# A change to a kernel

A Trainium2 kernel in raw Bass. Each change is traced through the code before it is run; then its result is given, and at the end why.

## The inputs

From the reference program:

~~~python
kernel_name = 'mk_vit_tower_cls_d2_tok_img1024_r4_85823e'
~~~

The reference program's inputs, by name, type and shape:

~~~text
x: float32 [8, 256, 64, 2]
cls_tok: float32 [1, 1, 256]
L0_tok_log_dt: float32 [256]
L0_tok_inv_A_real: float32 [256, 64]
L0_tok_A_imag: float32 [256, 64]
L0_tok_B_ri: float32 [256, 64, 2]
L0_attn_W_qkv: float32 [256, 768]
L0_attn_b_qkv: float32 [768]
L0_attn_W_proj: float32 [256, 256]
L0_attn_b_proj: float32 [256]
L0_ffn_Wr: float32 [256, 8]
L0_ffn_W1: float32 [8, 256, 384]
L0_ffn_W2: float32 [8, 384, 256]
L0_ffn_W3: float32 [8, 256, 384]
L1_attn_in_proj_w: float32 [768, 256]
L1_attn_in_proj_b: float32 [768]
L1_attn_out_proj_w: float32 [256, 256]
L1_attn_out_proj_b: float32 [256]
L1_attn_Qp_w: float32 [64, 256]
L1_attn_Qp_b: float32 [64]
L1_attn_Kp_w: float32 [64, 256]
L1_attn_Kp_b: float32 [64]
L1_attn_Vp_w: float32 [256, 256]
L1_attn_Vp_b: float32 [256]
L1_attn_lam: float32 []
L1_attn_ff1_w: float32 [1024, 256]
L1_attn_ff1_b: float32 [1024]
L1_attn_ff2_w: float32 [256, 1024]
L1_attn_ff2_b: float32 [256]
L1_attn_ln1_g: float32 [256]
L1_attn_ln1_b: float32 [256]
L1_attn_ln2_g: float32 [256]
L1_attn_ln2_b: float32 [256]
L1_ffn_w_gate: float32 [704, 256]
L1_ffn_w_up: float32 [704, 256]
L1_ffn_w_down: float32 [256, 704]
~~~

## The kernel

This version passes the check below. Parts that the changes do not touch are left out, as marked.

~~~python
import math
from contextlib import ExitStack
import concourse.bass as bass
from concourse import mybir
ALU = mybir.AluOpType
ACT = mybir.ActivationFunctionType
AX = mybir.AxisListType
F32 = mybir.dt.float32
I32 = mybir.dt.int32
U32 = mybir.dt.uint32
ds = bass.ds
P = 128
BATCH = 8
HID = 256
SEQ = 256
NST = 64
TOK = HID + 1
# ... lines 18 to 24 left out
        self.base, self.before, self.n = 0, 0, 0
    def begin(self):
        self.before, self.n = self.base + self.n, 0
# ... lines 28 to 50 left out
def bc(ap, axis, count):
    ap = ap.unsqueeze(axis)
# ... lines 53 to 78 left out
def tokenizer(nc, mem, io, loads, sem, sb, pb):
# ... lines 80 to 101 left out
    QB = sb("tk_qb", [P, 2, 2, HB, NB])
    KT = sb("tk_k", [P, BATCH * NA, HH])
    ps = pb("tk_ps", [P, 8, 512])
# ... lines 105 to 122 left out
    with nc.Block() as block:
# ... lines 124 to 146 left out
        def _(act):
            cp = nc.scalar.activation
            act.wait_ge(g_im, 1)
            cp(GP[:, 1], G[:, 1], ACT.Copy).then_inc(g_ps, 1)
            act.wait_ge(g_re, 1)
            cp(G[:, 0], GP[:, 0], ACT.Copy).then_inc(g_sb, 1)
            act.wait_ge(g_sb, 1)
            def first_step(k, p):
                cp(U[:, p].rearrange("p r h (c a) -> p r h c a", c=BATCH)[:, :, :, :, 0],
                   G[:, :, :, ds(k * HB, HB)].rearrange("p q c h -> p q h c"), ACT.Copy).then_inc(u_act, 1)
            def block_powers(k, p):
                cp(QB[:, p, :, :, :], Q[:, :, ds(k * HB, HB), :], ACT.Copy).then_inc(q_block, 1)
            def take(k, p):
                act.wait_ge(k_ps, k + 1)
                cp(KT[:, :, ds(k * HB // 2, HB // 2)].rearrange("p n i -> p i n"),
                   ps[:, p, :].rearrange("p (i n) -> p i n", n=BATCH * NA), ACT.Copy).then_inc(k_sb, 1)
# ... lines 163 to 175 left out
            for g in range(1, 8, 2):
                act.wait_ge(t_ps, g + 1)
                cp(*placed(g), ACT.Copy).then_inc(t_sb, 1)
# ... lines 179 to 260 left out
        def _(dve):
# ... lines 262 to 287 left out
            def grow(m, j, lo, n, parts):
                hs = slice(lo, lo + n)
# ... lines 290 to 359 left out
        def _(pe):
            def products(k, p, first):
# ... lines 362 to 369 left out
                for i in range(HB // 2):
                    for r in range(2):
                        for j in range(2):
                            for q in range(2):
                                rows = slice(q * NST, (q + 1) * NST)
                                outs = slice((2 * j + q) * NB, (2 * j + q + 1) * NB)
# ... lines 376 to 387 left out
            for g in range(BATCH):
                for a in range(NA):
                    for j in range(2):
                        half = slice(j * HH, (j + 1) * HH)
# ... lines 392 to 397 left out
def reciprocal_deviation(nc, pool, mem, s, ranges=(slice(0, TILES),)):
# ... lines 399 to 406 left out
def shift(nc, pool, mem, s, ranges=(slice(0, TILES),)):
# ... lines 408 to 445 left out
def banded_attention(nc, mem, w, loads, sem, sb, pb):
# ... lines 447 to 457 left out
    S = sb("ba_s", [P, 2, 2, TOK])
# ... lines 459 to 473 left out
    ps = pb("ba_ps", [P, 8, 512])
    XB, QB, KB, VB, CB, YB = 0, 1, 3, 5, 6, 7
    names = ("xn_ready", "x_ps", "xt_ready", "xc_ready", "q_ps", "k_ps", "qk_sb", "v_ps", "v_sb", "s_ps",
             "s_sb", "max_ready", "e_ready", "pt_ps", "pt_sb", "o_ps", "on_ready", "ot_ps", "ot_sb", "y_ps", "y_free",
# ... lines 478 to 481 left out
    FIRST, REST = (slice(0, 2), slice(CLS, TILES)), (slice(2, CLS),)
    with nc.Block() as block:
# ... lines 484 to 489 left out
        def _(pool):
# ... lines 491 to 523 left out
            reciprocal_deviation(nc, pool, mem, s, (slice(0, CLS),))
        @block.scalar
        def _(act):
            act.wait_ge(z["xct_ps"], 1)
            nc.scalar.activation(xTc[:, :, :], ps[:, YB, 0:KC * BATCH].rearrange("p (k b) -> p k b", k=KC),
                                 ACT.Copy).then_inc(z["xct_sb"], 1)
            def queries(u, p):
                act.wait_ge(z["x_ps"], u + 1)
                nc.scalar.activation(xT[:, p, :, 1:TOK], ps[:, XB, :].rearrange("p (k t) -> p k t", k=KC),
                                     ACT.Copy).then_inc(z["xt_ready"], 1)
# ... lines 534 to 544 left out
            def probs(u):
                act.wait_ge(z["pt_ps"], u + 1)
                nc.scalar.activation(pt[:, :, :], ps[:, KB, :].rearrange("p (c q) -> p c q", c=2), ACT.Copy
                                     ).then_inc(z["pt_sb"], 1)
            def turned_out(u):
                act.wait_ge(z["ot_ps"], u + 1)
                nc.scalar.activation(oT[:, :, :], ps[:, KB + 1, :].rearrange("p (m q) -> p m q", m=KC),
                                     ACT.Copy).then_inc(z["ot_sb"], 1)
            def body(u, p, first, more):
                act.wait_ge(z["s_ps"], u + 1)
                nc.scalar.activation(S[:, p], ps[:, QB:QB + 2, 0:TOK], ACT.Copy, scale=SCALE
# ... lines 556 to 563 left out
                for t in range(2):
                    nc.scalar.activation(E[:, p, t, :], S[:, p, t, :], ACT.Exp, bias=nm[:, p, t:t + 1],
                                         accum_out=sums[:, p, t:t + 1]).then_inc(z["e_ready"], 1)
# ... lines 567 to 574 left out
            nc.scalar.activation(S[0:BATCH, 0, 0, :], ps[0:BATCH, CB, 0:TOK], ACT.Copy, scale=SCALE
# ... lines 576 to 581 left out
            nc.scalar.activation(ptm[:, :, :, :].rearrange("p c b m -> p c (b m)")[:, :, 0:(ROWS + 1) * (BATCH - 1) + 1:ROWS + 1],
                                 ps[:, KB, 0:2 * BATCH].rearrange("p (c b) -> p c b", c=2), ACT.Copy
                                 ).then_inc(z["ptm_sb"], 1)
            act.wait_ge(z["oc_ps"], 1)
            nc.scalar.activation(oc[:, :], ps[:, VB, 0:SEQ], ACT.Copy).then_inc(z["oc_sb"], 1)
            act.wait_ge(z["oct_ps"], 1)
            nc.scalar.activation(oTc[:, :, :], ps[:, KB + 1, 0:KC * BATCH].rearrange("p (m b) -> p m b", m=KC),
                                 ACT.Copy).then_inc(z["oct_sb"], 1)
        @block.vector
        def _(dve):
# ... lines 592 to 609 left out
            def values(u):
# ... lines 611 to 614 left out
                tt(vc[:, ds(u, 1), :], ps[:, CB, 0:SEQ], w["bv"][:, :], ALU.add).then_inc(z["v_sb"], 1)
            def output(u, p):
                dve.wait_ge(z["e_ready"], 2 * u + 2)
# ... lines 618 to 693 left out
        def _(pe):
# ... lines 695 to 718 left out
            def values(u, p):
                for t in range(3):
                    for k in range(KC):
                        lhs = (xT[:, p, k, 1 + t * P:1 + (t + 1) * P] if t < 2 else
                               xT[:, p, k, 0:1].broadcast_to([P, P]))
                        last = nc.tensor.matmul(ps[:, VB, t * SEQ:(t + 1) * SEQ] if t < 2 else ps[:, CB, 0:SEQ],
# ... lines 725 to 727 left out
            def turn_probs(u, p):
                pe.wait_ge(z["e_ready"], 2 * u + 2)
# ... lines 730 to 766 left out
            def class_scores(images):
                for b in images:
                    for k in range(KC):
                        last = nc.tensor.matmul(ps[0:BATCH, CB, 0:TOK], qm[:, k, b, :], kT[:, b, k, :],
# ... lines 771 to 851 left out
        last = nc.tensor.matmul(out, lhs[a], rhs[b], start=start and i == 0,
                                stop=stop and i == 2)
# ... lines 854 to 862 left out
def routed_experts(nc, mem, w, d, loads, sem, sb, pb):
# ... lines 864 to 876 left out
    before = sb("ex_before", [P, P])
# ... lines 878 to 916 left out
    ps = pb("ex_ps", [P, 8, 512])
    LB, RB = 4, 3
    GROUPS = ((0, 2), (2, 4), (4, 8), (8, 12), (12, TILES))
    LBANKS = 4
    XB, GB, UB, TB, YB = 0, 2, 4, 6, 7
# ... lines 922 to 930 left out
    with nc.Block() as block:
# ... lines 932 to 959 left out
        def _(pool):
# ... lines 961 to 977 left out
            reciprocal_deviation(nc, pool, mem, s, (slice(CLS, TILES),))
# ... lines 979 to 989 left out
        def _(act):
            cp = nc.scalar.activation
            for u in range(BATCH + 1):
# ... lines 993 to 995 left out
                cols = BATCH if u == BATCH else 2 * P
                cp(xs[:, u % 2, :, 0:cols], ps[:, XB + u % 2, :].rearrange("p (k t) -> p k t", k=KC)[:, :, 0:cols],
                   ACT.Copy).then_inc(z["xs_ready"], 1)
            act.wait_ge(z["d_ready"], 1)
            cp(wt[:, :, :], wt[:, :, :], ACT.Exp).then_inc(z["ex_ready"], 1)
            def turned(t):
# ... lines 1002 to 1004 left out
                cp(xT[:, t % 2], ps[:, XB + t % 2, 0:2 * P].rearrange("p (k t) -> p k t", k=KC), ACT.Copy
                   ).then_inc(z["xt_ready"], 1)
            def result(t):
# ... lines 1008 to 1010 left out
                cp(y[:, t % 3, :], ps[:, YB, 0:SEQ], ACT.Copy).then_inc(z["y_ready"], 1)
# ... lines 1012 to 1023 left out
        def _(dve):
# ... lines 1025 to 1089 left out
            FIRST, REST = slice(0, FULL), slice(FULL, NT)
# ... lines 1091 to 1237 left out
        def _(pe):
            mm = nc.tensor.matmul
# ... lines 1240 to 1250 left out
            def gate(u):
                pe.wait_ge(z["xs_ready"], u + 1)
                g = next(g for g, (lo, hi) in enumerate(GROUPS) if lo <= 2 * u < hi)
                bank, at = LB + g % LBANKS, 2 * u - GROUPS[g][0]
                for t in range(1 if u == BATCH else 2):
                    for k in range(KC):
                        last = mm(ps[:, bank, (at + t) * NE:(at + t + 1) * NE], xs[:, u % 2, k, t * P:(t + 1) * P],
                                  w["wr"][:, k, :], start=(k == 0), stop=(k == KC - 1))
                last.then_inc(z["lg_ps"], 1)
            def ranks(g):
# ... lines 1261 to 1264 left out
                mm(ps[:, RB, lo * NE:hi * NE], before[:, :], sel[:, lo:hi, :].rearrange("p t e -> p (t e)"),
                   start=(g == 0), stop=False, skip_group_check=True)
                for t in range(lo, hi):
                    rest = TILES - t
                    last = mm(ps[:, RB, (t + 1) * NE:T1 * NE], ones[:, :], bc(sel[:, t, :], 1, rest),
# ... lines 1270 to 1288 left out
            def up(t, m, e):
                bank, done = ((GB, "g_ps"), (UB, "u_ps"))[m]
                for k in range(KC):
                    last = mm(ps[:, bank + t % 2, 0:HD], xT[:, t % 2, k, :],
# ... lines 1293 to 1302 left out
            def down(t, e):
# ... lines 1304 to 1306 left out
                for j in range(NJ):
                    last = mm(ps[:, YB, 0:SEQ], hT[:, t % 2, j, :], raw[:, ds(e, 1), 2, j * SEQ:(j + 1) * SEQ],
# ... lines 1309 to 1330 left out
def fused_attention(nc, mem, w, d, loads, sem, sb, pb):
    ident, zt, h = mem["ident"], mem["z"], mem["h"]
    pos_i, share, y_rows = mem["pos_i"], mem["share"], d["y_rows"]
    NH, DH, R, KEEP, FILL = 16, 16, 64, 51, 5
# ... lines 1335 to 1339 left out
    QUADS = NH // 4
    STRIP = 2 * DH
    TOKP = 264
# ... lines 1343 to 1358 left out
    v = sb("fa_v", [P, 2, 2, NH, STRIP])
# ... lines 1360 to 1363 left out
    vblk = sb("fa_vblk", [NH, 2, NH, STRIP])
# ... lines 1365 to 1369 left out
    pcT = sb("fa_pcT", [P, 2, 2, NH])
    eT = sb("fa_eT", [P, 8, 2 * SEQ])
    e0T = sb("fa_e0T", [NH, 2, TOK])
    cx = sb("fa_cx", [P, 2, QUADS, TOKP])
    sm = sb("fa_sm", [P, 33])
    rs = sb("fa_rs", [P, 33])
    rsb = sb("fa_rsb", [P, QUADS, TOKP])
    ccT = sb("fa_ccT", [P, QUADS, BATCH])
    E2 = sb("fa_e2", [P, 2, W5])
    WK = sb("fa_wk", [P, 2, W5])
    s2row = sb("fa_s2row", [1, TOK])
    nm2 = sb("fa_nm2", [P, 2])
    nm2c = sb("fa_nm2c", [BATCH, 1])
    sums2 = sb("fa_sums2", [P, 2])
    sums2c = sb("fa_sums2c", [BATCH, 1])
    top = sb("fa_top", [P, 8])
    rep = sb("fa_rep", [P, 8])
    kept = sb("fa_kept", [P, 2])
    r2 = sb("fa_r2", [P, 2])
    r2c = sb("fa_r2c", [BATCH, 1])
    wT = sb("fa_wT", [P, 2, 2 * P])
    wTc = sb("fa_wTc", [1, 2 * P])
    wcm = sb("fa_wcm", [P, 2, BATCH, BATCH])
    d8 = sb("fa_d8", [BATCH, BATCH])
    sg = sb("fa_sg", [P, 2])
    sbo = sb("fa_sbo", [P, SEQ])
    dm = sb("fa_dm", [P, KC, NH])
    got = sb("fa_got", [P, 2, 2, SEQ])
    late = got[0:BATCH].rearrange("p t a n -> p (t a n)")
    E2c, WKc, s2c = late[:, 0:W5], late[:, W5:2 * W5], late[:, 2 * W5:2 * W5 + TOK]
    at = sb("fa_at", [P, 2, 2], U32)
    bs, av, dev = sb("fa_bs", [P, 2, 6]), sb("fa_av", [P, 2, 2]), sb("fa_dev", [P, 2, 2])
    v2all = qs[:, 0, 0:BATCH * 2 * SEQ].bitcast(F32).rearrange(
# ... lines 1403 to 1415 stand in the diff
    z = {n: sem("fa_" + n, n in ("got_c", "got_in")) for n in names}
    ROUNDS_AT = {0: 2, 2: 2, 3: 2, 4: 2, 5: 2, 6: 1, 7: 2, 8: 1}
    SLOTS = 18
    TURNED_AT = {0: (0,), 1: (1,), 2: (2, 3), 3: (4,), 4: (5,), 5: (6,), 6: (7, 8), 7: (9,), 8: (10,), 9: (11,), 10: (12,),
                 11: (13,), 12: (14,), 13: (15,)}
    HEADS_AT = {10: (0, 1), 11: (2, 3), 12: (4, 5), 13: (6, 7), 14: (8, 9), 15: (10, 11), 16: (12, 13), 17: (14, 15)}
    MAXES_AT = {11: (0, 1), 12: (2, 3), 13: (4, 5), 14: (6, 7), 15: (8, 9), 16: (10, 11), 17: (12, 13, 14, 15)}
    def bank(j):
        return SB + 2 * ((j + 1) % 2 if j < 10 else j % 2)
    def staged(eng, body):
        body(0, 0, True, True, True, True)
        with eng.Fori(0, 2) as i:
            body(2 * i + 1, 1, False, True, True, True)
            body(2 * i + 2, 0, False, True, True, True)
        for u in range(5, BATCH):
            body(u, u % 2, False, u + 1 < BATCH, u + 2 < BATCH, False)
    def slots(strips):
        return strips[:, :, 0:LONG].rearrange("r p (h n) -> r p h n", h=NH)
    def head(j, lo, n):
        return slice(j * TOK + lo, j * TOK + lo + n)
    def group(g):
        return slice(8 * g, 8 * g + 8)
    with nc.Block() as block:
        @block.sync
        def _(sp):
# ... lines 1441 to 1459 left out
            def strips_in(u, p, part, out, read):
                sp.wait_ge(z[out], 64 * (u + 1))
                if u >= 2:
                    sp.wait_ge(z["st_ps"], N * (u - 1))
                if u:
                    sp.wait_ge(z[read], 32 * (part + 1) * u)
                src = d["fa_qk"][part, p].rearrange("a d h n -> a d (h n)")
                if part == 0:
                    for i in range(2):
                        sp.dma_start(qs[2 * DH * i:2 * DH * (i + 1), p, :].bitcast(F32), src.rearrange("a d n -> (a d) n")
                                     ).then_inc(z[read], 16)
                else:
                    for i in range(4):
                        sp.dma_start(ks[DH * i:DH * (i + 1), p, 0:LONG].bitcast(F32), src[i // 2]).then_inc(z[read], 16)
            def max_rows(u, p, g):
                sp.wait_ge(z["mt_taken"], 2 * u + g + 1)
                if not isinstance(u, int) or u >= 2:
                    sp.wait_ge(z["st_ps"], N * (u - 1))
                sp.dma_start(slots(qs)[ROWS:ROWS + 2, p, group(g), 1:TOK].bitcast(F32), mT[:, g, :]).then_inc(z["m_in"], 16)
            def class_scores(u):
                sp.wait_ge(z["s2row_ready"], u + 1)
                row = d["fa_s2c"][u:u + 1, :] if isinstance(u, int) else d["fa_s2c"][ds(u, 1), :]
                sp.dma_start(row, s2row[:, :]).then_inc(z["s2row_out"], 16)
            def values_out(u, p):
                sp.wait_ge(z["v2_taken"], 2 * u + 2)
                dst = d["fa_v2"][u] if isinstance(u, int) else d["fa_v2"][ds(u, 1)].rearrange("o p c n -> (o p) c n")
                sp.dma_start(dst, v2[:, p]).then_inc(z["v2_out"], 16)
            def sums_out(u, p):
                sp.wait_ge(z["clsq_taken"], u + 1)
                sp.wait_ge(z["cx_taken"], QUADS * (u + 1))
                if not isinstance(u, int) or u:
                    sp.wait_ge(z["sm_in"], 16 * u)
                sp.dma_start(d["fa_sum"].rearrange("j (c n) -> j c n", c=QUADS), cx[DH:P:STRIP, p, :, :]).then_inc(z["sm_out"], 16)
            def sums_in(u):
                sp.wait_ge(z["sm_out"], 16 * (u + 1))
                if not isinstance(u, int) or u:
                    sp.wait_ge(z["rs_ready"], u)
                sp.dma_start(sm[:, :], d["fa_sum"].rearrange("j (a b) -> (j a) b", b=33)).then_inc(z["sm_in"], 16)
            def shares_out(u):
                sp.wait_ge(z["rs_ready"], u + 1)
                if not isinstance(u, int) or u:
                    sp.wait_ge(z["rsb_in"], 64 * u)
                sp.dma_start(d["fa_rs"].rearrange("j (a b) -> (j a) b", b=33), rs[:, :]).then_inc(z["rs_out"], 16)
            def shares_in(u):
                sp.wait_ge(z["rs_out"], 16 * (u + 1))
                if not isinstance(u, int) or u:
                    sp.wait_ge(z["cn_ready"], u)
                for j in range(4):
                    sp.dma_start(rsb[STRIP * j:STRIP * (j + 1), :, :].rearrange("p c n -> p (c n)"),
                                 d["fa_rs"][j:j + 1].broadcast_to([STRIP, QUADS * TOKP])).then_inc(z["rsb_in"], 16)
            def all_class_scores():
                sp.wait_ge(z["s2row_out"], 16 * BATCH)
                sp.wait_ge(z["mixed"], BATCH + 1)
                sp.dma_start(s2c[:, :], d["fa_s2c"]).then_inc(z["s2c_in"], 16)
            def all_values():
                sp.wait_ge(z["v2_out"], 16 * BATCH)
                sp.wait_ge(z["st_ps"], N * (BATCH - 1))
# ... lines 1517 to 1560 left out
        def _(pool):
# ... lines 1562 to 1569 left out
            def routed_rows(u):
                if not isinstance(u, int) or u:
                    pool.wait_ge(z["mixed"], u + 1)
                g.tensor_copy(at[:, :, :], pos_i[:, :, ds(2 * u, 2)]).then_inc(z["at_ready"], 1)
                pool.wait_ge(z["at_ready"], u + 1)
                pool.sem_inc(z["pool_go"], 1)
                for t in range(2):
                    for a in range(2):
                        gather(got[:, t, a, :], at[:, a, t:t + 1], "got_in")
# ... lines 1579 to 1602 left out
            reciprocal_deviation(nc, pool, mem, s, (slice(CLS, TILES),))
            shift(nc, pool, mem, s, (slice(CLS, TILES),))
# ... lines 1605 to 1612 left out
            step(g.affine_select(out=dm[:, :, :], in_=dm[:, :, :], compare_op=ALU.is_ge, fill=0.0, base=0,
                                 pattern=[[128, KC], [-16, NH]], channel_multiplier=1))
            step(g.affine_select(out=dm[:, :, :], in_=dm[:, :, :], compare_op=ALU.is_ge, fill=0.0, base=15,
                                 pattern=[[-128, KC], [16, NH]], channel_multiplier=-1))
            def base(u):
                pool.wait_ge(z["xn_ready"], u + 1)
                g.tensor_tensor(zt[:, ds(2 * u, 2), :], xn[:, :, :], bc(sbo[:, :], 1, 2), ALU.add
                                ).then_inc(z["zb_ready"], 1)
            def low_parts(u, p):
                pool.wait_ge(z["qh_ready"], u + 1)
                g.tensor_tensor(qhl[:, 1], qf[:, p], qhl[:, 0], ALU.subtract).then_inc(z["ql_ready"], 1)
                pool.wait_ge(z["kh_ready"], u + 1)
                g.tensor_tensor(khl[:, 1], kf[:, :, :], khl[:, 0], ALU.subtract).then_inc(z["kl_ready"], 1)
            def class_blocks(u, p):
                if not isinstance(u, int) or u:
                    pool.wait_ge(z["cq_ps"], u)
                    pool.wait_ge(z["ck_ps"], u)
                pool.wait_ge(z["q_taken"], KC * (u + 1))
                pool.wait_ge(z["k_taken"], KC * (u + 1))
                g.tensor_tensor(qblk[:, :, :], qf[:, p, :, 0:1].broadcast_to([P, KC, NH]), dm[:, :, :], ALU.mult
                                ).then_inc(z["blk_ready"], 1)
                g.tensor_tensor(kblk[:, :, :], kf[:, :, 0:1].broadcast_to([P, KC, NH]), dm[:, :, :], ALU.mult
                                ).then_inc(z["blk_ready"], 1)
# ... lines 1636 to 1642 stand in the diff
                pool.wait_ge(z["rsb_in"], 64 * (u + 1))
                g.tensor_tensor(cx[:, p, :, 0:TOK], cx[:, p, :, 0:TOK], rsb[:, :, 0:TOK], ALU.mult
                                ).then_inc(z["cn_ready"], 1)
                pool.wait_ge(z["cn_ready"], u + 1)
                g.tensor_copy(ccT[:, :, ds(u, 1)], cx[:, p, :, SEQ:TOK]).then_inc(z["cc_ready"], 1)
            def share_weights(u, t):
                pool.wait_ge(z["wk_done"], 2 * u + t + 1)
                pool.sem_inc(z["pool_go"], 1)
                g.tensor_scalar(WK[:, t, 0:TOK], WK[:, t, 0:TOK], r2[:, t:t + 1], None, ALU.mult
                                ).then_inc(z["wk_ready"], 1)
            def low_maxima(u, k):
                pool.wait_ge(z["nmh_ready"], 2 * u + k + 1)
                g.tensor_tensor(nms[:, :, k, 1], nm[:, :, group(k)], nms[:, :, k, 0], ALU.subtract
                                ).then_inc(z["nms_ready"], 1)
            def body(u, p, first, more, two, three):
                if more:
                    base(u + 1)
                    low_parts(u + 1, 1 - p)
                    class_blocks(u + 1, 1 - p)
                if not first:
                    shared_context(u - 1, 1 - p)
                share_weights(u, 0)
                if more:
# ... lines 1666 to 1681 left out
            step(g.memset(vblk[:, :, :, :], 0.0))
            step(g.tensor_copy(vblk[:, 0, :, DH], ident[0:NH, 0:NH]))
            step(g.tensor_copy(vblk[:, 1, :, DH], ident[0:NH, 0:NH]))
# ... lines 1685 to 1692 left out
        def _(act):
# ... lines 1694 to 1706 left out
            def turned_rows(u):
                act.wait_ge(z["x_ps"], u + 1)
                cp(xT[:, :, 0:1], xTc[:, :, ds(u, 1)], ACT.Copy)
                cp(xT[:, :, 1:TOK], ps[:, FB, :].rearrange("p (k t) -> p k t", k=KC), ACT.Copy).then_inc(z["x_taken"], 1)
            def queries(u, p):
                if not isinstance(u, int) or u >= 2:
                    act.wait_ge(z["ql_ready"], u - 1)
                    act.wait_ge(z["blk_ready"], 2 * u - 2)
                    act.wait_ge(z["ck_ps"], u - 1)
                for c in range(KC):
                    act.wait_ge(z["q_ps"], KC * u + c + 1)
                    cp(qf[:, p, c, :], ps[:, SB + c, 0:TOK], ACT.Identity, bias=w["bqk"][:, c:c + 1], scale=0.25
                       ).then_inc(z["q_taken"], 1)
            def keys(u):
                if not isinstance(u, int) or u:
                    act.wait_ge(z["kl_ready"], u)
                    act.wait_ge(z["blk_ready"], 2 * u)
                for c in range(KC):
                    act.wait_ge(z["k_ps"], KC * u + c + 1)
                    cp(kf[:, c, :], ps[:, SB + 2 + c, 0:TOK], ACT.Identity, bias=w["bqk"][:, KC + c:KC + c + 1]
                       ).then_inc(z["k_taken"], 1)
            def sparse_operands(u):
                act.wait_ge(z["q2_ps"], 2 * u + 1)
                cp(q2[:, :], ps[0:R, SB, 0:TOK], ACT.Identity, bias=w["bq2"][:, 0:1], scale=0.125
                   ).then_inc(z["q2_taken"], 1)
                act.wait_ge(z["q2_ps"], 2 * u + 2)
# ... lines 1733 to 1739 stand in the diff
            def class_probs(u, p):
                act.wait_ge(z["mc_ready"], u + 1)
                if not isinstance(u, int) or u:
                    act.wait_ge(z["pt_ps"], u)
                cp(pc[:, :], ps[0:NH, SB, 0:TOK], ACT.Exp, bias=nmc[:, 0:1]).then_inc(z["pc_ready"], 1)
                if not isinstance(u, int) or u:
                    act.wait_ge(z["s2row_out"], 16 * u)
# ... lines 1747 to 1753 stand in the diff
                cp(pcT[:, p, :, :], ps[:, FB, 0:2 * NH].rearrange("p (c h) -> p c h", c=2), ACT.Copy
                   ).then_inc(z["pt_taken"], 1)
            def turned_maxima(u, k):
                act.wait_ge(z["mt_ps"], 2 * u + k + 1)
                if not isinstance(u, int) or u:
                    act.wait_ge(z["m_in"], 16 * (2 * u + k - 1))
                cp(mT[:, k, :], ps[0:NH, FB, 0:SEQ], ACT.Copy).then_inc(z["mt_taken"], 1)
            def class_keys(u, p):
                act.wait_ge(z["ck_ps"], u + 1)
                cp(e0T[:, p, 0:SEQ], ps[0:NH, FB, 0:SEQ], ACT.Exp).then_inc(z["e0_ready"], 1)
            def probs(u, j):
                act.wait_ge(z["st_ps"], N * u + j + 1)
                if not (isinstance(u, int) and u == 0 and j < 8):
                    act.wait_ge(z["quad_ps"], QUADS * u + j // 4 - 1)
                cp(eT[:, j % 8, :], ps[:, ST + j % 2, :], ACT.Exp).then_inc(z["e_ready"], 1)
            def take_quad(u, p, c):
                act.wait_ge(z["quad_ps"], QUADS * u + c + 1)
                if c == 0 and (not isinstance(u, int) or u >= 2):
                    act.wait_ge(z["proj_ps"], u - 1)
# ... lines 1773 to 1780 stand in the diff
                act.wait_ge(z["m2_ready"], u + 1)
                for t in range(2):
                    last = cp(E2[:, t, 0:TOK], ps[:, SB + 2 + t, 0:TOK], ACT.Exp, bias=nm2[:, t:t + 1],
                              accum_out=sums2[:, t:t + 1])
                last.then_inc(z["e2_ready"], 1)
            def class_row_probs():
                act.wait_ge(z["m2c_ready"], 1)
                cp(E2c[:, 0:TOK], s2c[:, :], ACT.Exp, bias=nm2c[:, 0:1], accum_out=sums2c[:, 0:1]
                   ).then_inc(z["e2c_ready"], 1)
            def turned_weights(u):
                act.wait_ge(z["wt_ps"], u + 1)
                if not isinstance(u, int) or u:
                    act.wait_ge(z["proj_ps"], u)
                cp(wT[:, :, :], ps[:, FB, :].rearrange("p (c q) -> p c q", c=2), ACT.Copy).then_inc(z["wt_taken"], 1)
            def turned_class_weights(u):
                act.wait_ge(z["wc_ps"], u + 1)
                cp(wTc[:, :], ps[0:1, FB, 0:2 * P], ACT.Copy).then_inc(z["wc_taken"], 1)
            def body(u, p, first, more, two, three):
                probs(u, 0)
                if more:
                    queries(u + 1, 1 - p)
                    keys(u + 1)
                probs(u, 1)
# ... lines 1804 to 1809 left out
                    sparse_operands(u + 1)
                probs(u, 5)
                take_quad(u, p, 0)
                probs(u, 6)
                probs(u, 7)
                probs(u, 8)
                probs(u, 9)
                take_quad(u, p, 1)
                if more:
                    class_probs(u + 1, 1 - p)
                probs(u, 10)
                if more:
                    values(u + 1, 1 - p, 0)
                else:
                    class_row_probs()
                probs(u, 11)
                if more:
                    values(u + 1, 1 - p, 1)
                probs(u, 12)
                take_quad(u, p, 2)
                probs(u, 13)
                if more:
                    turned_class_probs(u + 1, 1 - p)
                probs(u, 14)
# ... lines 1834 to 1844 stand in the diff
                if two:
                    turned_rows(u + 2)
            act.wait_ge(z["xct_ps"], 1)
            cp(xTc[:, :, :], ps[:, CB, 0:KC * BATCH].rearrange("p (k b) -> p k b", k=KC), ACT.Copy
               ).then_inc(z["xct_sb"], 1)
            rows(0)
            act.wait_ge(z["xct_sb"], 1)
            turned_rows(0)
            act.wait_ge(z["w_ready"], 1)
            queries(0, 0)
            keys(0)
            sparse_operands(0)
            values(0, 0, 0)
            values(0, 0, 1)
            class_probs(0, 0)
            turned_class_probs(0, 0)
            rows(1)
            sparse_probs(0)
            turned_maxima(0, 0)
            turned_rows(1)
            staged(act, body)
        @block.vector
        def _(dve):
            tt, ts, stt = nc.vector.tensor_tensor, nc.vector.tensor_scalar, nc.vector.scalar_tensor_tensor
# ... lines 1869 to 1871 left out
            s(nc.vector.memset(cx[:, :, :, TOK:TOKP], 1.0))
# ... lines 1873 to 1880 left out
            def mix_class():
                rows = slice(0, BATCH)
# ... lines 1883 to 1889 left out
            def mix(u, part):
# ... lines 1891 to 1909 left out
                for t in range(2):
                    tile = ds(2 * u + t, 1)
                    mx(stt(h[:, tile, :], got[:, t, part, :].unsqueeze(1), share[:, part, tile], h[:, tile, :], ALU.mult,
# ... lines 1913 to 1919 left out
            s(nc.vector.memset(v[:, :, :, :, DH:STRIP], 0.0))
# ... lines 1921 to 1944 left out
            def class_max(u):
# ... lines 1946 to 1948 left out
                nc.vector.tensor_reduce(nmc[:, :], ps[0:NH, SB, 0:TOK], AX.X, ALU.max, negate=True
                                        ).then_inc(z["mc_ready"], 1)
            def head_max(u, j):
# ... lines 1952 to 1955 left out
                b = bank(j)
# ... lines 1957 to 1963 left out
            def sparse_max(u):
# ... lines 1965 to 1967 left out
                nc.vector.tensor_reduce(nm2[:, :], ps[:, SB + 2:SB + 4, 0:TOK], AX.X, ALU.max, negate=True
# ... lines 1969 to 2002 left out
            def shares(u):
                dve.wait_ge(z["sm_in"], 16 * (u + 1))
                if not isinstance(u, int) or u:
                    dve.wait_ge(z["rs_out"], 16 * u)
                nc.vector.reciprocal(rs[:, :], sm[:, :]).then_inc(z["rs_ready"], 1)
# ... lines 2008 to 2023 left out
            def class_row_weights():
                dve.wait_ge(z["e2c_ready"], 1)
                B8 = slice(0, BATCH)
# ... lines 2027 to 2034 left out
                for c in range(2):
                    s(tt(wcm[:, c], bc(ps[:, SB, c * BATCH:(c + 1) * BATCH], 1, BATCH), mem["eye8"][:, :, :], ALU.mult))
# ... lines 2037 to 2104 left out
            s(tt(zt[0:BATCH, CLS, :], zt[0:BATCH, CLS, :], ps[0:BATCH, SB + 2, 0:SEQ], ALU.add))
# ... lines 2106 to 2111 left out
        def _(pe):
            mm = nc.tensor.matmul
# ... lines 2114 to 2122 left out
            def projected(u, j, name):
# ... lines 2124 to 2126 left out
                for c in range(KC):
                    lo = (KC * j + c) * P
                    for k in range(KC):
                        last = mm(ps[:, SB + 2 * j + c, 0:TOK], w["qk"][:, k, lo:lo + P], xT[:, k, :],
                                  start=(k == 0), stop=(k == KC - 1))
                    last.then_inc(z[name], 1)
            def sparse_operands(u):
                pe.wait_ge(z["q_taken"], KC * (u + 1))
                for j in range(2):
                    for k in range(KC):
                        last = mm(ps[0:R, SB + j, 0:TOK], w["qk2"][:, k, j * R:(j + 1) * R], xT[:, k, :],
                                  start=(k == 0), stop=(k == KC - 1))
                    last.then_inc(z["q2_ps"], 1)
            def values(u, t):
                if t == 0 and isinstance(u, int) and u == 0:
                    pe.wait_ge(z["x_taken"], 1)
                elif t == 0 and isinstance(u, int) and u == 1:
                    pe.wait_ge(z["e0_ready"], 2)
# ... lines 2145 to 2149 left out
                for k in range(KC):
                    last = mm(ps[:, FB, :], xT[:, k, 1 + t * P:1 + (t + 1) * P], w["v"][:, k, :], start=(k == 0),
                              stop=(k == KC - 1))
                last.then_inc(z["v_ps"], 1)
            def class_query(u):
                pe.wait_ge(z["q2_taken"], 2 * u + 2)
                pe.wait_ge(z["blk_ready"], 2 * u + 2)
                for c in range(KC):
                    mm(ps[0:NH, SB, 0:TOK], qblk[:, c, :], kf[:, c, :], start=(c == 0), stop=(c == KC - 1))
                mm(ps[0:1, SB + 1, 0:TOK], q2[:, 0:1], k2[:, :], start=True, stop=True).then_inc(z["cq_ps"], 1)
            def head_scores(u, p, j):
# ... lines 2161 to 2173 left out
                b = bank(j)
                for t in range(2):
                    last = mm(ps[:, b + t, 0:WID], qs[0:ROWS, p, head(j, 1 + t * P, P)], ks[0:ROWS, p, head(j, 0, WID)],
                              start=True, stop=True)
                last.then_inc(z["s_ps"], 1)
            def sparse_scores(u):
                pe.wait_ge(z["max_done"], N * u + 9)
                for t in range(2):
                    last = mm(ps[:, SB + 2 + t, 0:TOK], q2[:, 1 + t * P:1 + (t + 1) * P], k2[:, :], start=True, stop=True)
# ... lines 2183 to 2192 left out
            def turn_maxima(u, k, more):
                pe.wait_ge(z["nms_ready"], 2 * u + k + 1)
                if k == 0:
                    if isinstance(u, int) and u == 0:
                        pe.wait_ge(z["pt_taken"], 1)
# ... lines 2198 to 2204 left out
                    last = nc.tensor.transpose(ps[0:NH, FB, t * P:(t + 1) * P], nms[:, t, k, :, :].rearrange("p a h -> p (a h)"), ident[:, :])
                last.then_inc(z["mt_ps"], 1)
            def class_keys(u, p):
                pe.wait_ge(z["mt_taken"], 2 * u + 2)
                pe.wait_ge(z["max_done"], N * (u + 1))
                for c in range(KC):
                    mm(ps[0:NH, FB, 0:SEQ], kblk[:, c, :], qf[:, p, c, 1:TOK], start=(c == 0), stop=False)
                for t in range(2):
                    last = mm(ps[0:NH, FB, t * P:(t + 1) * P], nm[:, t, :], ident[:, :], start=False, stop=(t == 1))
                last.then_inc(z["ck_ps"], 1)
            def turned_scores(u, p, j):
                if j == 0:
                    pe.wait_ge(z["m_in"], 16 * (2 * u + 1))
                elif j == 8:
                    pe.wait_ge(z["m_in"], 16 * (2 * u + 2))
                if not (isinstance(u, int) and u == 0 and j < 2):
                    pe.wait_ge(z["e_ready"], N * u + j - 1)
                for c in range(2):
                    last = mm(ps[:, ST + j % 2, c * SEQ:(c + 1) * SEQ], ks[0:ROWS + 2, p, head(j, 1 + c * P, P)],
                              qs[0:ROWS + 2, p, head(j, 1, SEQ)], start=True, stop=True)
                last.then_inc(z["st_ps"], 1)
            def quad(u, p, c):
                pe.wait_ge(z["e_ready"], N * u + 4 * c + 4)
# ... lines 2228 to 2254 stand in the diff
                    pe.wait_ge(z["pt_taken"], u + 2)
                else:
                    pe.wait_ge(z["z_added"], u)
                for c in range(2):
                    for t in range(2):
                        last = nc.tensor.transpose(ps[:, FB, (c * 2 + t) * P:(c * 2 + t + 1) * P],
                                                   WK[:, t, 1 + c * P:1 + (c + 1) * P], ident[:, :])
                last.then_inc(z["wt_ps"], 1)
            def turn_class_weights(u):
                pe.wait_ge(z["wt_taken"], u + 1)
                for t in range(2):
                    last = nc.tensor.transpose(ps[0:1, FB, t * P:(t + 1) * P], WK[:, t, 0:1], ident[:, :])
                last.then_inc(z["wc_ps"], 1)
            def project(u, p, done=False):
                if done:
                    pe.wait_ge(z["wc_taken"], u + 1)
                else:
                    pe.wait_ge(z["cn_ready"], u + 1)
                    pe.wait_ge(z["e0_ready"], 2 * u + 4)
                pe.wait_ge(z["v2_taken"], 2 * u + 2)
                pe.wait_ge(z["v2c_in"], 16 * (u + 1))
                for t in range(2):
                    dst, cols = ps[:, FB, t * SEQ:(t + 1) * SEQ], slice(t * P, (t + 1) * P)
                    for k in range(2):
                        mm(dst, wT[:, k, cols], v2[:, p, k, :], start=(k == 0), stop=False)
                    mm(dst, wTc[:, cols], v2c[:, p, :], start=False, stop=False)
                    if done and t == 0:
                        pe.wait_ge(z["cn_ready"], u + 1)
                    for c in range(QUADS):
                        last = mm(dst, cx[:, p, c, cols], w["o"][:, c, :], start=False, stop=(c == QUADS - 1))
                last.then_inc(z["proj_ps"], 1)
            def class_rows():
                pe.wait_ge(z["wkc_ready"], 1)
                for c in range(2):
                    last = nc.tensor.transpose(ps[:, SB, c * BATCH:(c + 1) * BATCH], WKc[:, 1 + c * P:1 + (c + 1) * P],
# ... lines 2290 to 2293 left out
                for b in range(BATCH):
                    for c in range(2):
                        mm(ps[0:BATCH, SB + 2, 0:SEQ], wcm[:, c, b, :], v2all[:, b, c, :], start=(b + c == 0), stop=False)
                mm(ps[0:BATCH, SB + 2, 0:SEQ], d8[:, :], vc8[:, SEQ:2 * SEQ], start=False, stop=False)
            def body(u, p, first, more, two, three):
                for sl in range(SLOTS):
                    for j in TURNED_AT.get(sl, ()):
                        turned_scores(u, p, j)
                    if sl == 0 and more:
                        projected(u + 1, 0, "q_ps")
                        projected(u + 1, 1, "k_ps")
                    if sl == 1:
                        turn_maxima(u, 1, more)
                    if sl == 2:
                        class_keys(u, p)
                    if sl == 3 and more:
                        sparse_operands(u + 1)
                    if sl in (4, 7, 10, 14):
                        quad(u, p, {4: 0, 7: 1, 10: 2, 14: 3}[sl])
                    if sl == 5 and not first:
                        project(u - 1, 1 - p)
                    if sl == 8 and more:
                        class_query(u + 1)
                    if sl in (8, 9) and more:
                        values(u + 1, sl - 8)
                    if sl == 11 and more:
                        turn_class_probs(u + 1)
# ... lines 2321 to 2327 stand in the diff
                    elif sl == 16:
                        class_rows()
                    if more:
                        for j in HEADS_AT.get(sl, ()):
                            head_scores(u + 1, 1 - p, j)
                            if j == 9:
                                sparse_scores(u + 1)
                    if sl == 17 and two:
                        turn_rows(u + 2)
            pe.wait_ge(z["xnc_ready"], 1)
            for k in range(KC):
                last = nc.tensor.transpose(ps[:, CB, k * BATCH:(k + 1) * BATCH], xnc[0:BATCH, k * P:(k + 1) * P],
                                           ident[0:BATCH, 0:BATCH])
            last.then_inc(z["xct_ps"], 1)
            turn_rows(0)
            projected(0, 0, "q_ps")
            projected(0, 1, "k_ps")
            sparse_operands(0)
            for k in range(KC):
                last = mm(ps[0:BATCH, ST, :], xTc[:, k, :], w["v"][:, k, :], start=(k == 0), stop=(k == KC - 1))
            last.then_inc(z["vc_ps"], 1)
            pe.wait_ge(z["wo_ready"], 1)
            for c in range(QUADS):
                last = mm(ps[:, ST + 1, 0:SEQ], w["bvs"][:, c:c + 1].broadcast_to([P, P]), w["o"][:, c, :], start=(c == 0),
                          stop=(c == QUADS - 1))
# ... lines 2353 to 2368 left out
            for c in range(QUADS):
                last = mm(ps[0:BATCH, SB + 2, 0:SEQ], ccT[:, c, :], w["o"][:, c, :], start=False, stop=(c == QUADS - 1))
            last.then_inc(z["yc_ps"], 1)
def feed_forward(nc, mem, w, weights, own, loads, sem, sb, pb):
# ... lines 2373 to 2388 left out
    ps = pb("ff_ps", [P, 8, 512])
    XB, HB, YB = 0, 2, 6
# ... lines 2391 to 2401 left out
    with nc.Block() as block:
# ... lines 2403 to 2414 left out
        def _(pool):
            s = Steps(pool, z["pst"])
            for some in (slice(0, 2), slice(2, TILES)):
# ... lines 2418 to 2547 left out
        def _(pe):
            mm = nc.tensor.matmul
# ... lines 2550 to 2557 left out
            def hidden(u, p):
# ... lines 2559 to 2561 left out
                for f in range(NF):
                    for k in range(KC):
                        last = mm(ps[:, HB + 2 * p + f // 4, (f % 4) * P:(f % 4 + 1) * P],
# ... lines 2565 to 2567 left out
            def body(u, p, first, more):
# ... lines 2569 to 2575 left out
                for f in range(NF):
                    last = mm(ps[:, YB + p, 0:SEQ], hid[:, p, f, :], w["f2"][:, f, :], start=(f == 0),
# ... lines 2578 to 2590 left out
    s(nc.vector.tensor_reduce(sc, src, AX.X, ALU.max, apply_absolute_value=True))
# ... lines 2592 to 2612 left out
def quantised_ffn(nc, mem, w, out, sem, sb, pb):
# ... lines 2614 to 2634 left out
    ps = pb("qf_ps", [P, 8, 512])
    DB, GB, TB, YB = 0, 1, 5, 7
# ... lines 2637 to 2660 left out
    def turned_weights(j):
        bank = ps[:, 1 + j % 7, :]
        if j < 6:
            g, a = divmod(j, 3)
            n = min(2 * P, HI - 2 * P * a)
            return [(wg[:, g, :, 2 * P * a:2 * P * a + n], bank.rearrange("p (k n) -> p k n", k=KC)[:, :, 0:n])]
        a = j - 6
        src = bank.rearrange("p (c r) -> p c r", c=2)
# ... lines 2669 to 2671 left out
    with nc.Block() as block:
# ... lines 2673 to 2682 left out
        def _(pool):
            s = Steps(pool, z["pst"])
            for some in (slice(0, 2), slice(2, TILES)):
# ... lines 2686 to 2709 left out
        def _(act):
# ... lines 2711 to 2719 left out
            for j in range(9):
                if j % 2 == 0:
                    act.wait_ge(z["wt_ps"], j + 1)
                    for dst, src in turned_weights(j):
                        last = cp(dst, src, ACT.Copy)
                    last.then_inc(z["wt_act"], 1)
            def rows(u):
# ... lines 2727 to 2729 left out
                cp(xT[:, :, :], ps[:, TB + 1, XC:XC + 2 * P].rearrange("p (k t) -> p k t", k=KC), ACT.Copy
                   ).then_inc(z["xt_ready"], 1)
            def hidden(u, turned):
# ... lines 2733 to 2735 left out
                cp(hT[:, 0:4, :], ps[:, TB, :].rearrange("p (k t) -> p k t", k=4), ACT.Copy)
                if turned is not None:
                    act.wait_ge(z["x_ps"], turned)
                cp(hT[:, 4, :], ps[:, TB + 1, 0:P], ACT.Copy)
                cp(hT[0:64, 5, :], ps[0:64, TB + 1, P:2 * P], ACT.Copy).then_inc(z["ht_ready"], 1)
# ... lines 2741 to 2817 left out
        def _(pe):
            mm = nc.tensor.matmul
# ... lines 2820 to 2855 left out
            def project(u):
# ... lines 2857 to 2859 left out
                for c in range(NH6):
                    n = min(P, HI - c * P)
                    last = mm(ps[:, YB, 0:SEQ], hT[0:n, c, :], wd[0:n, c, :], start=(c == 0), stop=(c == NH6 - 1))
                last.then_inc(z["y_ps"], 1)
            def body(u, p):
# ... lines 2865 to 2867 left out
                for g, name in ((0, "gate_ps"), (1, "up_ps")):
                    if g and started(u):
                        pe.wait_ge(z["hid_done"], u)
                    for a in range(2):
                        for k in range(KC):
                            last = mm(ps[:, GB + 2 * g + a, 0:HALF], xT[:, k, :],
# ... lines 2874 to 3028 left out
~~~

## The check

Each version is built for the chip and then run in the instruction-level simulator with its race detector on. The run must end, and the outputs must be finite and agree with the reference within bounds. A version can fail by a data race, a semaphore race, a deadlock, NaN or inf, wrong values, a read of memory that it has not written, or a refusal by the build. The simulator fills memory that was never written with NaN and refuses most reads of bytes that still belong to an earlier tile. The race detector takes semaphore waits and drains, with what follows from them, as order. Queue order serves between TensorE's matmuls and transposes, except in the row-tile case below; on another engine it does not order a compute instruction's write after an earlier compute instruction's read, whatever the distance. It also counts as data races, when nothing orders them, two engines on one PSUM bank and 32-partition quadrant, reads included; two matmuls from different row tiles of one tiling mode into one bank and quadrant; and two Pool instructions in which different Q7 cores both read or both write the same 16 partitions, the cores being counted from each operand's start partition. A wait on an engine's compute instruction covers its earlier compute instructions. Most reads of SBUF or PSUM bytes last written under another tensor's name are refused, padding included.

## Change 1, to the kernel above

~~~diff
--- before.py
+++ after.py
@@ -1403,13 +1403,14 @@
         "p (b c n) -> p b c n", b=BATCH, c=2)
     ps = pb("fa_ps", [P, 8, 512])
     SB, ST, CB, FB = 0, 4, 6, 7
+    CLASS = SB + 3, 2 * SEQ - QUADS
     names = ("norm_ready", "pst", "vst", "vtop", "vfin", "ast", "sig_ready", "w_ready", "wo_ready", "sbo_ps", "sbo_ready", "const_ready",
              "xnc_ready", "xct_ps", "xct_sb", "vc_ps", "vc_ready", "vc_out", "vc_in", "v2c_in", "xn_ready", "zb_ready", "x_ps", "x_taken",
              "q_ps", "q_taken", "k_ps", "k_taken", "qh_ready", "kh_ready", "ql_ready", "kl_ready", "blk_ready", "vblk_ready",
              "q_out", "k_out", "q_in", "k_in", "q2_ps", "q2_taken", "v_ps", "va_taken", "v2_taken", "v2_out", "cq_ps", "mc_ready",
              "pc_ready", "s2row_ready", "s2row_out", "s_ps", "max_done", "nmh_ready", "nms_ready", "mt_ps", "mt_taken", "m_in", "pt_ps",
              "pt_taken", "s2_ps", "m2_ready", "e2_ready", "wk_done", "wk_ready", "wt_ps", "wt_taken", "wc_ps", "wc_taken", "ck_ps",
-             "e0_ready", "st_ps", "e_ready", "quad_ps", "cx_taken", "clsq_ps", "clsq_taken", "sm_out", "sm_in", "rs_ready", "rs_out",
+             "e0_ready", "st_ps", "e_ready", "quad_ps", "cx_taken", "clsq_taken", "sm_out", "sm_in", "rs_ready", "rs_out",
              "rsb_in", "cn_ready", "cc_ready", "proj_ps", "z_added", "fetched", "s2c_in", "m2c_ready", "e2c_ready", "wkc_ready",
              "wct_ps", "wcm_ready", "v2_in", "yc_ps", "dve_go", "pool_go", "pe_go",
              "at_ready", "got_c", "got_in", "vcomb", "mixed", "pnorm", "normc_ready")
@@ -1636,7 +1637,7 @@
             def class_values(u, p):
                 pool.wait_ge(z["vc_in"], 16 * (u + 1))
                 if not isinstance(u, int) or u >= 2:
-                    pool.wait_ge(z["clsq_ps"], u - 1)
+                    pool.wait_ge(z["quad_ps"], QUADS * (u - 1))
                 g.tensor_tensor(vblk[:, p, :, 0:DH], vcb[:, p, :].rearrange("k (h d) -> k h d", h=NH),
                                 bc(ident[0:NH, 0:NH], 2, DH), ALU.mult).then_inc(z["vblk_ready"], 1)
             def shared_context(u, p):
@@ -1733,7 +1734,7 @@
                 cp(k2[:, :], ps[0:R, SB + 1, 0:TOK], ACT.Identity, bias=w["bq2"][:, 1:2]).then_inc(z["q2_taken"], 1)
             def values(u, p, t):
                 if t == 0 and (not isinstance(u, int) or u >= 2):
-                    act.wait_ge(z["clsq_ps"], u - 1)
+                    act.wait_ge(z["quad_ps"], QUADS * (u - 1))
                 act.wait_ge(z["v_ps"], 2 * u + t + 1)
                 cp(v[:, p, t, :, 0:DH], ps[:, FB, 0:SEQ].rearrange("p (h d) -> p h d", h=NH), ACT.Copy
                    ).then_inc(z["va_taken"], 1)
@@ -1747,7 +1748,7 @@
                 cp(s2row[:, :], ps[0:1, SB + 1, 0:TOK], ACT.Copy).then_inc(z["s2row_ready"], 1)
                 act.wait_ge(z["pc_ready"], u + 1)
                 if not isinstance(u, int) or u >= 2:
-                    act.wait_ge(z["clsq_ps"], u - 1)
+                    act.wait_ge(z["quad_ps"], QUADS * (u - 1))
                 cp(e0T[:, p, SEQ:TOK], pc[:, 0:1], ACT.Copy).then_inc(z["e0_ready"], 1)
             def turned_class_probs(u, p):
                 act.wait_ge(z["pt_ps"], u + 1)
@@ -1773,8 +1774,9 @@
                     act.wait_ge(z["cc_ready"], u - 1)
                 cp(cx[:, p, c, 0:SEQ], ps[:, CB, (c % 2) * SEQ:(c % 2 + 1) * SEQ], ACT.Copy).then_inc(z["cx_taken"], 1)
             def take_class(u, p):
-                act.wait_ge(z["clsq_ps"], u + 1)
-                cp(cx[:, p, :, SEQ:TOK], ps[:, CB, 0:QUADS].unsqueeze(2), ACT.Copy).then_inc(z["clsq_taken"], 1)
+                act.wait_ge(z["quad_ps"], QUADS * (u + 1))
+                cp(cx[:, p, :, SEQ:TOK], ps[:, CLASS[0], CLASS[1]:CLASS[1] + QUADS].unsqueeze(2), ACT.Copy
+                   ).then_inc(z["clsq_taken"], 1)
             def sparse_probs(u):
                 if not isinstance(u, int) or u:
                     act.wait_ge(z["wk_done"], 2 * u)
@@ -1834,11 +1836,11 @@
                 probs(u, 15)
                 turned_weights(u)
                 take_quad(u, p, 3)
+                take_class(u, p)
                 if two:
                     rows(u + 2)
                 if more:
                     sparse_probs(u + 1)
-                take_class(u, p)
                 turned_class_weights(u)
                 if more:
                     turned_maxima(u + 1, 0)
@@ -2228,27 +2230,24 @@
                 if c == 0:
                     pe.wait_ge(z["e0_ready"], 2 * u + 2)
                     pe.wait_ge(z["vblk_ready"], u + 1)
+                    pe.wait_ge(z["pt_taken"], u + 1)
                     if not isinstance(u, int) or u:
                         pe.wait_ge(z["clsq_taken"], u)
                 if not (isinstance(u, int) and u == 0 and c == 0):
                     pe.wait_ge(z["cx_taken"], QUADS * u + c)
                 cols = slice((c % 2) * SEQ, (c % 2 + 1) * SEQ)
+                bank, at = CLASS[0], slice(CLASS[1] + c, CLASS[1] + c + 1)
                 mm(ps[:, CB, cols], vblk[:, p, 4 * c:4 * c + 4, :], e0T[:, p, 0:SEQ], start=True, stop=False)
+                mm(ps[:, bank, at], vblk[:, p, 4 * c:4 * c + 4, :], e0T[:, p, SEQ:TOK], start=True, stop=False)
+                for k in range(2):
+                    for j in range(4):
+                        mm(ps[STRIP * j:STRIP * (j + 1), bank, at], v[:, p, k, 4 * c + j, :],
+                           pcT[:, p, k, 4 * c + j:4 * c + j + 1], start=False, stop=(k == 1))
                 for k in range(2):
                     for j in range(4):
                         last = mm(ps[STRIP * j:STRIP * (j + 1), CB, cols], v[:, p, k, 4 * c + j, :],
                                   eT[:, (4 * c + j) % 8, k * SEQ:(k + 1) * SEQ], start=False, stop=(k == 1))
                 last.then_inc(z["quad_ps"], 1)
-            def class_context(u, p):
-                pe.wait_ge(z["cx_taken"], QUADS * u + 4)
-                pe.wait_ge(z["pt_taken"], u + 1)
-                for c in range(QUADS):
-                    mm(ps[:, CB, c:c + 1], vblk[:, p, 4 * c:4 * c + 4, :], e0T[:, p, SEQ:TOK], start=True, stop=False)
-                    for k in range(2):
-                        for j in range(4):
-                            last = mm(ps[STRIP * j:STRIP * (j + 1), CB, c:c + 1], v[:, p, k, 4 * c + j, :],
-                                      pcT[:, p, k, 4 * c + j:4 * c + j + 1], start=False, stop=(k == 1))
-                last.then_inc(z["clsq_ps"], 1)
             def turn_weights(u, more):
                 pe.wait_ge(z["wk_ready"], 2 * u + 2)
                 if more:
@@ -2321,7 +2320,6 @@
                     if sl == 13:
                         turn_weights(u, more)
                     if sl == 15:
-                        class_context(u, p)
                         turn_class_weights(u)
                     if sl == 16 and more:
                         turn_maxima(u + 1, 0, True)
~~~

### Trace

1. The diff, hunk by hunk.
   - Names: `CLASS = SB + 3, 2 * SEQ - QUADS` is bank 3, column 512 - 4 = 508; semaphore `clsq_ps` is dropped.
   - Pool `class_values`: the wait before rewriting `vblk[:, p]` becomes `quad_ps >= 4(u-1)`.
   - ACT `values`: the same for `v[:, p]`.
   - ACT `class_probs`: the same for `e0T[:, p, SEQ:TOK]`.
   - ACT `take_class`: waits for `quad_ps >= 4(u+1)` and reads bank 3, columns 508..511, instead of bank 6, columns 0..3.
   - ACT `body`: `take_class` moves ahead of `rows` and `sparse_probs`.
   - PE `quad`: takes the `pt_taken` wait and the class matmuls into bank 3; `class_context` is removed.
   - PE `body`: the call in slot 15 goes.

2. Replaced waits. The old `clsq_ps >= u-1` said that the class matmuls of round u-2 were over. Now those matmuls sit inside `quad`, ahead of its `last.then_inc(z["quad_ps"], 1)`. With u = 2, `quad_ps >= 4` is quad 3 of round 0, and PE matmuls complete in program order, so every read of `vblk`, `v` and `e0T` in slot p = 0 is finished. At u = 7, 24 is the end of round 5, the last user of p = 1. These close. A leftover use of `clsq_ps` in the omitted lines cannot be excluded, but no printed line has one.

3. `pcT`. Does the new reader in `quad` meet a rewrite? `turned_class_probs(u+1, 1-p)` waits for `pt_ps >= u+2`, raised in PE slot 11 of round u, after all of round u-1's quads. That closes. First use: `quad(0,0,0)` waits for `pt_taken >= 1`, given by the preamble's `turned_class_probs(0, 0)`. In round u it needs u+1, given by round u-1's ACT body ahead of `probs(u-1, 14)`. No cycle.

4. `has_written`. Does a foreign `start=True` in bank 3 break an open class column? Inside one `quad`, the `start=True` matmul over 128 partitions and its eight followers in column 508+c run consecutively on PE for that bank; bank 6's group lies in another bank. The start for c = 1 clears bits over bank 3 but keeps column 508's data. Projections, head scores and sparse scores each finish their group without a `quad` inside. By the Trainium skill's PSUM page the flag clears bits, not data, so column sums survive until read. Other writers use columns 0:TOK, that is 0..256, or 0:WID. Values close, provided that WID stays at or below 508; WID's definition is left out.

5. Operands. `ps[:, 3, 508+c:509+c]` is fp32, one column, ending at 512; the [128,1] output from `vblk` with 16 contraction rows and the [32,1] outputs per quadrant have the shapes of the removed code. Legal.

6. Who else touches bank 3 while `quad` writes it? The bank is not reserved: `projected(u+1, 1)` writes SB+2+c, `keys` reads it, and `head_scores` writes `b + t` with `b = bank(j)`. For j = 0, 2, 4, 6, 8, bank(j) is 2, so t = 1 is bank 3. `sparse_scores` writes banks 2 and 3 too.
   - Quad 0 (slot 4) against `keys(u+1)` on ACT: quad 0 waits for `e_ready >= 16u+4`, that is `probs(u,3)`, and `keys(u+1)` stands before `probs(u,1)` in ACT's body. Closed by `pe.wait_ge(z["e_ready"], N * u + 4 * c + 4)`.
   - Quad 1 (slot 7) and quad 2 (slot 10, before that slot's heads): no new bank 3 reader has started since `keys`. Closed.

7. Quad 3 (slot 14) at u = 0. Slot 13 issues heads 6 and 7 of round 1; head 6 writes banks 2 and 3, and DVE's `head_max(1, 6)` takes it (`MAXES_AT` slot 14). Is that reduction finished before quad 3 writes bank 3? Quad 3's waits are `e_ready >= 16` and `cx_taken >= 3`, both ACT. `probs(0,15)` depends on `turned_scores(0,0,15)`, issued in slot 13 ahead of head 6; `take_quad(0,0,2)` is earlier still. Neither says anything about `max_done` for head 6. Head 7 uses banks 0 and 1, so its bank reuse concerns head 5. The body of `head_max` is left out, but `b = bank(j)` indexes what it reads. This is a likely DVE-read against PE-write conflict on bank 3.

8. The reader side, whose deciding lines are printed. `take_class(u, p)` reads bank 3 on all 128 partitions after `quad_ps >= 4(u+1)`. What does PE do next? In slot 14, after `quad(u, p, 3)`, `HEADS_AT[14] = (8, 9)` issues `head_scores(u+1, 1-p, 8)`. bank(8) = 0 + 2*((8+1) % 2) = 2, so t = 1 writes `ps[:, 3, 0:WID]`. Then j == 9 runs `sparse_scores(u+1)`, which writes `ps[:, SB + 2 + t, 0:TOK]`, bank 3 again.

9. Could some wait hold those writes behind `take_class`? The only printed PE wait on `clsq_taken` is in `quad` at c == 0 of the next round. `sparse_scores` waits for `max_done >= 16(u+1)+9`, a DVE count of head maxima 0 to 8. A chain from `take_class` to those maxima would be needed; DVE's unseen waits in `head_max` are not a printed link. The opposite direction fails too: `take_class` needs only `quad_ps`, given before head 8. `sparse_probs(u+1)`, which needs `sparse_scores`, now follows `take_class` on ACT, so it cannot put the scores before the read.

10. Do the left-out waits at the head of `head_scores` order it? They were written for banks 0 to 3 when `take_class` read bank 6. Any wait for an ACT event later than `take_class` would come from `turned_class_weights`, `turned_maxima(u+1, 0)` or `sparse_probs(u+1)`. The last needs the sparse scores, which follow head 8 on PE, so head 8 waiting on it would deadlock; the second needs PE's `turn_maxima(u+1, 0)` in slot 16, and the first needs PE slot 15, both after head 8. Those events are no plausible cover for head 8. Different columns do not help: the Trainium skill's PSUM page says that a different address in the same bank and quadrant still collides.

11. Middle and last trips. At u = 3 the pattern repeats with p = 1. At u = 7 `more` is false and no heads are issued, so only rounds 0 to 6 are exposed. The first exposure is round 0, slot 14. `sums_out` still waits for both `clsq_taken` and `cx_taken`, so SBUF `cx` is ordered.

12. Weighing. Waits, counts, values and accumulation close, and no deadlock appears. What remains is bank sharing: the class columns were parked in a bank that the next round's head scores still rotate through. The firmest fault is ACT's `take_class` read of bank 3 against PE's `head_scores(u+1, ., 8)` and `sparse_scores(u+1)`; next is quad 3 against the DVE's read for head 6. The forecast is a PSUM bank conflict reported as a data race, first in round 0 around slot 14. The residual doubt lies in the left-out waits of `head_scores`.

Verdict before the run: it fails with a data race (chance of passing: 7 in 100).

### Result

The version failed with a data race.

~~~text
PsumBankConflict: PSUM bank conflict (core 0): DVE READ(fa_ps) and the earlier PE WRITE(fa_ps) both use PSUM bank 3, partitions 0-31, and nothing orders them: the earlier instruction is PE instruction #1765 and engine DVE is only synchronized with PE instructions through #1761.
Prior Instruction I-10822 :  PE Matmult out=[dt.float32@fa_ps_set+2047:[[4096, 128], [1, 1]]] in=[dt.float32@fa_e0T_set+256:[[514, 16], [1, 1]], dt.float32@fa_vblk_set+384:[[1024, 16], [1, 128]]] start_tensor_calc=True stop_tensor_calc=False tile_size=(32, 128) tile_position=(0, 0) 
Current Instruction I-9083 : DVE TensorReduce wait:S[fa_s_ps]>=23 out=[dt.float32@fa_nm_set+6:[[32, 128], [16, 2]]] in=[dt.float32@fa_ps_set+1024:[[4096, 128], [512, 2], [1, 257]]] op=AluOpType.max axis=AxisListType.X negate=True  update:S[fa_max_done]++1
~~~

## Trying a fix

Step 7 found it: `s_ps` >= 23 is `head_max(1, 6)` on banks 2 and 3, and `fa_ps_set+2047` is quad 3's column 511. Step 8's `take_class` shares the cause. A repair can take the class columns out of bank 3; serial quads leave half of `CB` spare.

~~~diff
--- before.py
+++ after.py
@@ -1404,5 +1404,5 @@
     ps = pb("fa_ps", [P, 8, 512])
     SB, ST, CB, FB = 0, 4, 6, 7
-    CLASS = SB + 3, 2 * SEQ - QUADS
+    CLASS = CB, 2 * SEQ - QUADS
     names = ("norm_ready", "pst", "vst", "vtop", "vfin", "ast", "sig_ready", "w_ready", "wo_ready", "sbo_ps", "sbo_ready", "const_ready",
              "xnc_ready", "xct_ps", "xct_sb", "vc_ps", "vc_ready", "vc_out", "vc_in", "v2c_in", "xn_ready", "zb_ready", "x_ps", "x_taken",
@@ -1773,5 +1773,5 @@
                     act.wait_ge(z["proj_ps"], u - 1)
                     act.wait_ge(z["cc_ready"], u - 1)
-                cp(cx[:, p, c, 0:SEQ], ps[:, CB, (c % 2) * SEQ:(c % 2 + 1) * SEQ], ACT.Copy).then_inc(z["cx_taken"], 1)
+                cp(cx[:, p, c, 0:SEQ], ps[:, CB, 0:SEQ], ACT.Copy).then_inc(z["cx_taken"], 1)
             def take_class(u, p):
                 act.wait_ge(z["quad_ps"], QUADS * (u + 1))
@@ -2236,12 +2236,12 @@
                 if not (isinstance(u, int) and u == 0 and c == 0):
                     pe.wait_ge(z["cx_taken"], QUADS * u + c)
-                cols = slice((c % 2) * SEQ, (c % 2 + 1) * SEQ)
+                cols = slice(0, SEQ)
                 bank, at = CLASS[0], slice(CLASS[1] + c, CLASS[1] + c + 1)
-                mm(ps[:, CB, cols], vblk[:, p, 4 * c:4 * c + 4, :], e0T[:, p, 0:SEQ], start=True, stop=False)
                 mm(ps[:, bank, at], vblk[:, p, 4 * c:4 * c + 4, :], e0T[:, p, SEQ:TOK], start=True, stop=False)
                 for k in range(2):
                     for j in range(4):
                         mm(ps[STRIP * j:STRIP * (j + 1), bank, at], v[:, p, k, 4 * c + j, :],
-                           pcT[:, p, k, 4 * c + j:4 * c + j + 1], start=False, stop=(k == 1))
+                                  pcT[:, p, k, 4 * c + j:4 * c + j + 1], start=False, stop=(k == 1))
+                mm(ps[:, CB, cols], vblk[:, p, 4 * c:4 * c + 4, :], e0T[:, p, 0:SEQ], start=True, stop=False)
                 for k in range(2):
                     for j in range(4):
~~~

Each quad waits for the copy of the one before, so all four can use columns 0 to 255 of bank 6, clear of 508 to 511. The class group now ends before the token group's `start=True`, which clears bits but keeps data. The next round's first quad waits for `clsq_taken`, so `take_class` is ordered. The new risk is the accumulation order within bank 6; no count changes, and a pass is likely. Left-out users of bank 6 are the remaining doubt. Chance of passing: 90 in 100.

The patched version passed the check.

The run confirms that the patched version builds, has no reported conflict and gives values within bounds; it was not run on a chip. The patch cures the fault: the class columns leave bank 3, and bank 6 was already handed over by `cx_taken` and `clsq_taken`. It gives up the choice of bank 3 and the alternating halves of bank 6, which order did not need because each quad waits for the copy before it. The doubt about left-out users of bank 6 did not come true.

## Why change 1 failed

The rule that decides the case, from the check and the Trainium skill's PSUM page, is that two engines must be ordered by bank and quadrant, whatever the columns. Where the two overlap, a chip collides too and readers mostly get wrong data.

Before the change the class sums sat in bank 6, where `cx_taken` and `clsq_taken` ordered PE's writes against ACT's reads.

The trace in hindsight. The forecast was right. Step 7 decided it, though it called the pair only "likely" because the body of `head_max` is left out; the message settles that nothing orders that DVE read against quad 3.

Step 12 puts first "The firmest fault is ACT's `take_class` read"; the pair reported is the one that it ranked "next".

The `take_class` pair of steps 8 to 10 is not in the message and rests on left-out waits of `head_scores`, so step 8 overstates with "whose deciding lines are printed". Step 10's list of later ACT events also leaves out `rows(u + 2)` and `turned_rows(u + 2)`. The patched version has neither pair, since its class columns are in bank 6. The WID doubt of step 4 stays open: the message shows the 257-column read, not the width of the write; the patched version no longer depends on it.

To carry over. When a result is moved into spare columns of another PSUM bank, list every instruction that still reads or writes that bank in the same quadrants, and look for a wait that orders each against the new writes and reads of other engines; free columns do not count.
